# A change to a kernel

A Trainium2 kernel in Tile for eight cores. Each change is traced through the code before it is run; then its result is given, and at the end why.

## The inputs

From the reference program:

~~~python
kernel_name = 'mk_cond_seq_d1_seqx_r2_8b4419'
_drawn_inputs = setup_float32
def setup_float32(seed: int=0):
    np.random.seed(seed)
    _w = jnp.asarray
    def _rec_inputs():
        import jax
        import jax.numpy as jnp
        _rk = jax.random.key(0)
        x = -0.0003929 + 0.9999 * jax.random.normal(jax.random.fold_in(_rk, 1), (4, 1024, 512), jnp.float32)
        _lenS = 1024 - jax.random.randint(jax.random.fold_in(_rk, 7), (4,), 0, max(1, 1024 // 4) + 1, jnp.int32)
        _lenS2 = 1024 - jax.random.randint(jax.random.fold_in(_rk, 8), (4,), 0, max(1, 1024 // 4) + 1, jnp.int32)
        cond_256 = -0.0209273 + 1.04763 * jax.random.normal(jax.random.fold_in(_rk, 11), (4, 128), jnp.float32)
        return (x, cond_256)
    x, cond_256 = _rec_inputs()
    def _L0_cond_setup():
        import jax, jax.numpy as jnp
        import numpy as np
        EPS = 1e-06
        def act_quant(x):
            scale = 127.0 / jnp.clip(jnp.max(jnp.abs(x), axis=-1, keepdims=True), 1e-05, None)
            return jnp.clip(jnp.round(x * scale), -128.0, 127.0) / scale
        def weight_quant(w):
            scale = 1.0 / jnp.clip(jnp.mean(jnp.abs(w)), 1e-05, None)
            return jnp.clip(jnp.round(w * scale), -1.0, 1.0) / scale
        key = jax.random.key(0)
        k0, k1, k2, k3, k4 = jax.random.split(key, 5)
        B, S, D, FF, C = (4, 2048, 512, 2048, 128)
        return {'x': jax.random.normal(k0, (B, S, D), jnp.float32), 'cond': jax.random.normal(k1, (B, C), jnp.float32), 'norm_w': jax.random.normal(k2, (D, C), jnp.float32) * 0.02, 'up_w': jax.random.normal(k3, (2 * FF, D), jnp.float32) * 0.02, 'down_w': jax.random.normal(k4, (D, FF), jnp.float32) * 0.02}
    _L0_cond_all = _L0_cond_setup()
    _L0_cond_in = {k: v for k, v in _L0_cond_all.items() if k in ('norm_w', 'up_w', 'down_w')}
    del _L0_cond_all
    return {'x': x, 'cond_256': cond_256, 'L0_cond_norm_w': _L0_cond_in['norm_w'], 'L0_cond_up_w': _L0_cond_in['up_w'], 'L0_cond_down_w': _L0_cond_in['down_w']}
def setup_float32(seed=0):
    import zlib
    import numpy as np
    out = dict(_drawn_inputs(seed))
    spreads = {}
    factors = {}
    for name, (base, spread) in spreads.items():
        noise = np.random.default_rng([zlib.crc32(name.encode()), seed]).standard_normal(out[name].shape)
        drawn = base * np.exp(spread * noise) if base else spread * noise
        out[name] = jnp.asarray(drawn.astype(out[name].dtype))
    for name, factor in factors.items():
        out[name] = (out[name] * factor).astype(out[name].dtype)
    return out
def setup_inputs():
    return {k: jnp.asarray(v).astype(jnp.bfloat16) for k, v in setup_float32(0).items()}
~~~

## The kernel

This version passes the check below.

~~~python
import concourse.bass as bass
from concourse import mybir
from concourse.libnrt import PhysicalAddress, logical_to_physical_core_id
from concourse.replica_groups import get_dma_mask_from_physical
from concourse.masks import make_identity
ACT = mybir.ActivationFunctionType
ALU = mybir.AluOpType
BF16 = mybir.dt.bfloat16
F32 = mybir.dt.float32
I8 = mybir.dt.int8
U16 = mybir.dt.uint16
X = mybir.AxisListType.X
D = 512
FF = 2048
T = 512
KD = D // 128
NV = FF // 128
NT = T // 128
SPLIT = 12
EPS = 1e-6
def input_shard_spec():
    return {
        "x": (("core_a", "core_b"), "hbm", None),
        "cond_256": (("core_a", "core_b"), None),
    }
def kernel(tc, ins, outs):
    nc = tc.nc
    x = ins["x"][:, :, :].flatten_outer_dims()
    cond, nw, up, dn = ins["cond_256"], ins["L0_cond_norm_w"], ins["L0_cond_up_w"], ins["L0_cond_down_w"]
    out = outs[0][:, :, :].flatten_outer_dims()
    from contextlib import ExitStack
    with ExitStack() as es:
        cst = es.enter_context(tc.tile_pool(name="cst", bufs=1))
        wk = es.enter_context(tc.tile_pool(name="wk", bufs=3))
        pu = es.enter_context(tc.tile_pool(name="pu", bufs=2, space=bass.MemoryType.PSUM))
        pm = es.enter_context(tc.tile_pool(name="pm", bufs=2, space=bass.MemoryType.PSUM))
        xs = []
        for t in range(NT):
            xt = cst.tile([128, D], BF16, name=f"x{t}")
            nc.scalar.dma_start(out=xt[:], in_=x[t * 128:(t + 1) * 128, :])
            xs.append(xt)
        condb = cst.tile([128, 128], BF16, name="condb")
        nc.gpsimd.dma_start(out=condb[:], in_=cond[0:1, :].to_broadcast([128, 128]))
        nws = cst.tile([128, KD, 128], BF16, name="nws")
        nc.gpsimd.dma_start(out=nws[:], in_=nw[:, :].rearrange("(k p) c -> p k c", p=128))
        wv, wg = {}, {}
        def load_up(v0, n):
            a = cst.tile([128, KD, n * 128], BF16, name=f"wv{v0}")
            b = cst.tile([128, KD, n * 128], BF16, name=f"wg{v0}")
            nc.sync.dma_start_transpose(out=a[:], in_=up[v0 * 128:(v0 + n) * 128, :])
            nc.sync.dma_start_transpose(out=b[:], in_=up[FF + v0 * 128:FF + (v0 + n) * 128, :])
            for i in range(n):
                wv[v0 + i] = (a, i)
                wg[v0 + i] = (b, i)
        load_up(0, 1)
        load_up(1, 1)
        for v0 in range(2, NV, 2):
            load_up(v0, 2)
        dT = []
        for c in range(4):
            d = cst.tile([128, 4, D], BF16, name=f"dT{c}")
            nc.sync.dma_start_transpose(out=d[:], in_=dn[:, c * 512:(c + 1) * 512])
            dT.append(d)
        identf = cst.tile([128, 128], F32, name="identf")
        make_identity(nc, identf[:])
        ident = cst.tile([128, 128], BF16, name="ident")
        nc.vector.tensor_copy(ident[:], identf[:])
        ones = cst.tile([128, 128], F32, name="ones")
        nc.vector.memset(ones[:], 1.0)
        sc = cst.tile([128, KD], F32, name="sc")
        scp = cst.tile([128, KD, 128], F32, name="scp")
        nc.vector.tensor_tensor(out=scp[:], in0=nws[:], in1=condb[:].unsqueeze(1).to_broadcast([128, KD, 128]), op=ALU.mult)
        nc.vector.tensor_reduce(out=sc[:], in_=scp[:], axis=X, op=ALU.add)
        nc.vector.tensor_scalar(out=sc[:], in0=sc[:], scalar1=1.0, scalar2=None, op0=ALU.add)
        hT = cst.tile([128, KD, T], BF16, name="hT")
        epst = cst.tile([128, 1], F32, name="epst")
        nc.vector.memset(epst[:], EPS)
        for t in range(NT):
            sq = wk.tile([128, D], BF16, name="sq")
            ss = wk.tile([128, 1], F32, name="ss")
            nc.scalar.activation(out=sq[:], in_=xs[t][:], func=ACT.Square, accum_out=ss[:])
            std = wk.tile([128, 1], F32, name="std")
            nc.scalar.activation(out=std[:], in_=ss[:], func=ACT.Sqrt, bias=epst[:], scale=1.0 / D)
            rs = wk.tile([128, 1], F32, name="rs")
            nc.vector.reciprocal(out=rs[:], in_=std[:])
            xn = wk.tile([128, D], BF16, name="xn")
            nc.vector.tensor_scalar(out=xn[:], in0=xs[t][:], scalar1=rs[:], scalar2=None, op0=ALU.mult)
            pt = pm.tile([128, KD, 128], BF16, name="m")
            for k in range(KD):
                nc.tensor.transpose(pt[:, k, :], xn[:, k * 128:(k + 1) * 128], ident[:])
            for k in range(KD):
                nc.vector.tensor_scalar(out=hT[:, k, t * 128:(t + 1) * 128], in0=pt[:, k, :], scalar1=sc[:, k:k + 1], scalar2=None, op0=ALU.mult)
        acc = cst.tile([128, T], BF16, name="acc")
        nc.vector.memset(acc[:], 0.0)
        hs = {}
        def up_tile(v, lo, n):
            pv = pu.tile([128, 512], F32, name="pv")
            pg = pu.tile([128, 512], F32, name="pg")
            for dst, (w, i) in ((pg, wg[v]), (pv, wv[v])):
                for k in range(KD):
                    nc.tensor.matmul(dst[:, :n], lhsT=w[:, k, i * 128:(i + 1) * 128], rhs=hT[:, k, lo:lo + n], start=k == 0, stop=k == KD - 1)
            g = wk.tile([128, 512], BF16, name="g")
            nc.scalar.activation(out=g[:, :n], in_=pg[:, :n], func=ACT.Gelu)
            if v not in hs:
                hs[v] = cst.tile([128, T], BF16, name=f"h{v}")
            h = hs[v]
            nc.vector.tensor_tensor(out=h[:, lo:lo + n], in0=pv[:, :n], in1=g[:, :n], op=ALU.mult)
            ha = wk.tile([128, 512], BF16, name="ha")
            nc.vector.tensor_scalar(out=ha[:, :n].bitcast(U16), in0=h[:, lo:lo + n].bitcast(U16), scalar1=0x7FFF, scalar2=None, op0=ALU.bitwise_and)
            nc.vector.tensor_tensor(out=acc[:, lo:lo + n], in0=ha[:, :n], in1=acc[:, lo:lo + n], op=ALU.max)
        for v in range(SPLIT):
            up_tile(v, 0, 512)
        wsum = cst.tile([128, 4], F32, name="wsum")
        for c in range(4):
            junk = wk.tile([128, 4 * D], BF16, name="junk", bufs=1)
            nc.scalar.activation(out=junk[:], in_=dT[c][:].rearrange("p a b -> p (a b)"), func=ACT.Abs, accum_out=wsum[:, c:c + 1])
        wtot = cst.tile([128, 1], F32, name="wtot")
        nc.vector.tensor_reduce(out=wtot[:], in_=wsum[:], axis=X, op=ALU.add)
        pw = pm.tile([128, 1], F32, name="m")
        nc.tensor.matmul(pw[:], lhsT=ones[:], rhs=wtot[:], start=True, stop=True)
        wmean = cst.tile([128, 1], F32, name="wmean")
        nc.vector.tensor_scalar(out=wmean[:], in0=pw[:], scalar1=1.0 / (D * FF), scalar2=1e-5, op0=ALU.mult, op1=ALU.max)
        thr = cst.tile([128, 2], F32, name="thr")
        nc.vector.tensor_scalar(out=thr[:, 0:1], in0=wmean[:], scalar1=0.5, scalar2=None, op0=ALU.mult)
        nc.vector.tensor_scalar(out=thr[:, 1:2], in0=wmean[:], scalar1=-0.5, scalar2=None, op0=ALU.mult)
        wq = []
        for c in range(4):
            q = cst.tile([128, 4, D], BF16, name=f"wq{c}")
            a = wk.tile([128, 4 * D], BF16, name="wa", bufs=2)
            src = dT[c][:].rearrange("p a b -> p (a b)")
            nc.vector.tensor_scalar(out=a[:], in0=src, scalar1=thr[:, 0:1], scalar2=None, op0=ALU.is_gt)
            nc.vector.scalar_tensor_tensor(out=q[:].rearrange("p a b -> p (a b)"), in0=src, scalar=thr[:, 1:2], in1=a[:], op0=ALU.is_lt, op1=ALU.subtract)
            wq.append(q)
        sB = {}
        inv = {}
        def scales(gi):
            lo = gi * 256
            pt = pm.tile([128, 2, 128], BF16, name="m")
            for j in range(2):
                nc.tensor.transpose(pt[:, j, :], acc[:, lo + j * 128:lo + (j + 1) * 128], ident[:])
            am = cst.tile([128, 2], F32, name=f"am{gi}")
            nc.vector.tensor_reduce(out=am[:], in_=pt[:], axis=X, op=ALU.max)
            nc.vector.tensor_scalar(out=am[:], in0=am[:], scalar1=1e-5, scalar2=None, op0=ALU.max)
            rc = cst.tile([128, 2], F32, name=f"rc{gi}")
            nc.vector.reciprocal(out=rc[:], in_=am[:])
            dg = cst.tile([128, 2, 128], F32, name=f"dg{gi}")
            for j in range(2):
                nc.vector.tensor_scalar(out=dg[:, j, :], in0=identf[:], scalar1=rc[:, j:j + 1], scalar2=127.0, op0=ALU.mult, op1=ALU.mult)
            iv = cst.tile([128, 2], F32, name=f"iv{gi}")
            nc.vector.tensor_scalar(out=iv[:], in0=am[:], scalar1=wmean[:], scalar2=-1.0 / 127.0, op0=ALU.mult, op1=ALU.mult)
            inv[gi] = iv
            pb = pm.tile([128, 256], F32, name="m")
            for j in range(2):
                nc.tensor.matmul(pb[:, j * 128:(j + 1) * 128], lhsT=ones[:], rhs=dg[:, j, :], start=True, stop=True)
            s = cst.tile([128, 256], F32, name=f"sB{gi}")
            nc.scalar.copy(out=s[:], in_=pb[:])
            sB[gi] = s
        qT = {}
        def quant(gi, v0):
            lo = gi * 256
            qi = wk.tile([128, 2, 256], I8, name="qi")
            q = cst.tile([128, 2, 256], BF16, name=f"q{gi}_{v0}")
            for i in range(2):
                nc.vector.tensor_tensor(out=qi[:, i, :], in0=hs[v0 + i][:, lo:lo + 256], in1=sB[gi][:], op=ALU.mult)
            nc.scalar.copy(out=q[:], in_=qi[:])
            for i in range(2):
                qT[gi, v0 + i] = (q, i)
        ys = {}
        def down(gi, j):
            t = gi * 2 + j
            py = pm.tile([128, D], F32, name="y")
            for v in range(NV):
                q, i = qT[gi, v]
                nc.tensor.matmul(py[:], lhsT=q[:, i, j * 128:(j + 1) * 128], rhs=wq[v // 4][:, v % 4, :], start=v == 0, stop=v == NV - 1)
            y = cst.tile([128, D], BF16, name=f"y{t}")
            nc.vector.scalar_tensor_tensor(out=y[:], in0=py[:], scalar=inv[gi][:, j:j + 1], in1=xs[t][:], op0=ALU.mult, op1=ALU.add)
            ys[t] = y
        for v in range(SPLIT, NV):
            up_tile(v, 0, 256)
        scales(0)
        for v in range(SPLIT, NV):
            up_tile(v, 256, 256)
        for v0 in range(0, NV, 2):
            quant(0, v0)
        scales(1)
        down(0, 0)
        for v0 in range(0, NV, 2):
            quant(1, v0)
        down(0, 1)
        down(1, 0)
        down(1, 1)
        recv = cst.tile([128, NT, 8, D], BF16, name="recv")
        with tc.collective(replica_groups=[list(range(8))], shared_outs=[recv[:]], sems=NT) as cc:
            for t in range(NT):
                for arm in tc.SwitchCoreId([mybir.EngineType.Pool]):
                    r = arm.logical % 8
                    me = logical_to_physical_core_id(arm.logical, arm.node_id_4)
                    dst = logical_to_physical_core_id(arm.logical - r, arm.node_id_4)
                    mask = get_dma_mask_from_physical(me, dst)
                    pa = PhysicalAddress.from_phys(dst, node_id=arm.node_id_4)
                    if r:
                        cc.remote_dma(recv[:, t, r, :], ys[t][:], remote_sem=cc.sems[t], pid=pa.pnc, routing_id=pa.rid, dma_engine_mask=mask)
                    else:
                        cc.wait_entry_barrier(synchronizes=[recv[:, t, 1:, :]])
                        n = 0
                        for s in range(1, 8):
                            m = get_dma_mask_from_physical(logical_to_physical_core_id(arm.logical + s, arm.node_id_4), dst)
                            n += bin(m).count("1")
                        cc.wait_inc(cc.sems[t], n, acquire=[recv[:, t, 1:, :]])
                        nc.gpsimd.dma_start(out=out[t * 128:(t + 1) * 128, :], in_=ys[t][:])
                        nc.gpsimd.dma_start(
                            out=out.rearrange("(r t p) d -> t p r d", r=8, p=128)[t, :, 1:, :],
                            in_=recv[:, t, 1:, :])
~~~

## The check

Each version is built for the chip and then run in the instruction-level simulator with its race detector on. The run must end, and the outputs must be finite and agree with the reference within bounds. A version can fail by a data race, a semaphore race, a deadlock, NaN or inf, wrong values, a read of memory that it has not written, or a refusal by the build. The simulator fills memory that was never written with NaN and refuses most reads of bytes that still belong to an earlier tile. Tile gives a tile its slot at its first write; tiles of one tag take their slots in the order in which the code first writes them, while other ready work may be reordered; a deadlock over slots is found when the kernel is built.

## Change 1, to the kernel above

~~~diff
--- before.py
+++ after.py
@@ -1,4 +1,5 @@
 import concourse.bass as bass
+from contextlib import ExitStack
 from concourse import mybir
 from concourse.libnrt import PhysicalAddress, logical_to_physical_core_id
 from concourse.replica_groups import get_dma_mask_from_physical
@@ -7,16 +8,17 @@
 ALU = mybir.AluOpType
 BF16 = mybir.dt.bfloat16
 F32 = mybir.dt.float32
-I8 = mybir.dt.int8
+I16 = mybir.dt.int16
 U16 = mybir.dt.uint16
 X = mybir.AxisListType.X
+ENG = mybir.EngineType
 D = 512
 FF = 2048
 T = 512
+G = 256
 KD = D // 128
 NV = FF // 128
-NT = T // 128
-SPLIT = 12
+SPLIT = 8
 EPS = 1e-6
 def input_shard_spec():
     return {
@@ -28,186 +30,218 @@
     x = ins["x"][:, :, :].flatten_outer_dims()
     cond, nw, up, dn = ins["cond_256"], ins["L0_cond_norm_w"], ins["L0_cond_up_w"], ins["L0_cond_down_w"]
     out = outs[0][:, :, :].flatten_outer_dims()
-    from contextlib import ExitStack
     with ExitStack() as es:
         cst = es.enter_context(tc.tile_pool(name="cst", bufs=1))
         wk = es.enter_context(tc.tile_pool(name="wk", bufs=3))
         pu = es.enter_context(tc.tile_pool(name="pu", bufs=2, space=bass.MemoryType.PSUM))
         pm = es.enter_context(tc.tile_pool(name="pm", bufs=2, space=bass.MemoryType.PSUM))
-        xs = []
-        for t in range(NT):
-            xt = cst.tile([128, D], BF16, name=f"x{t}")
-            nc.scalar.dma_start(out=xt[:], in_=x[t * 128:(t + 1) * 128, :])
-            xs.append(xt)
-        condb = cst.tile([128, 128], BF16, name="condb")
-        nc.gpsimd.dma_start(out=condb[:], in_=cond[0:1, :].to_broadcast([128, 128]))
-        nws = cst.tile([128, KD, 128], BF16, name="nws")
-        nc.gpsimd.dma_start(out=nws[:], in_=nw[:, :].rearrange("(k p) c -> p k c", p=128))
-        wv, wg = {}, {}
-        def load_up(v0, n):
-            a = cst.tile([128, KD, n * 128], BF16, name=f"wv{v0}")
-            b = cst.tile([128, KD, n * 128], BF16, name=f"wg{v0}")
-            nc.sync.dma_start_transpose(out=a[:], in_=up[v0 * 128:(v0 + n) * 128, :])
-            nc.sync.dma_start_transpose(out=b[:], in_=up[FF + v0 * 128:FF + (v0 + n) * 128, :])
-            for i in range(n):
-                wv[v0 + i] = (a, i)
-                wg[v0 + i] = (b, i)
-        load_up(0, 1)
-        load_up(1, 1)
-        for v0 in range(2, NV, 2):
-            load_up(v0, 2)
+        xT = [cst.tile([128, KD, G], BF16, name=f"xT{g}") for g in range(2)]
+        W = {}
+        def load_x(g):
+            nc.sync.dma_start_transpose(out=xT[g][:], in_=x[g * G:(g + 1) * G, :])
+        def load_w(v, n):
+            for h in (1, 0):
+                w = cst.tile([128, KD, n * 128], BF16, name=f"w{h}_{v}")
+                nc.sync.dma_start_transpose(out=w[:], in_=up[h * FF + v * 128:h * FF + (v + n) * 128, :])
+                for i in range(n):
+                    W[h, v + i] = (w, i * 128)
         dT = []
-        for c in range(4):
+        def load_d(c):
             d = cst.tile([128, 4, D], BF16, name=f"dT{c}")
             nc.sync.dma_start_transpose(out=d[:], in_=dn[:, c * 512:(c + 1) * 512])
             dT.append(d)
+        xs_t = [cst.tile([128, 2, D], BF16, name=f"xs{g}") for g in range(2)]
+        xs = [xs_t[t // 2][:, t % 2, :] for t in range(4)]
+        nc.scalar.dma_start(out=xs_t[0][:], in_=x[:G].rearrange("(t p) d -> p t d", p=128))
+        nws = cst.tile([128, KD, 128], BF16, name="nws")
+        nc.scalar.dma_start(out=nws[:], in_=nw[:, :].rearrange("(k p) c -> p k c", p=128))
+        nc.scalar.dma_start(out=xs_t[1][:], in_=x[G:].rearrange("(t p) d -> p t d", p=128))
+        condb = cst.tile([128, 128], BF16, name="condb")
+        nc.gpsimd.dma_start(out=condb[:], in_=cond[0:1, :].to_broadcast([128, 128]))
+        load_x(0)
+        load_w(0, 2)
+        load_x(1)
+        load_w(2, 2)
+        load_w(4, 4)
+        load_d(0)
+        load_d(1)
+        load_w(8, 4)
+        load_d(2)
+        load_d(3)
+        load_w(12, 4)
+        onesd = cst.tile([128, 128], BF16, name="onesd")
+        nc.vector.memset(onesd[:], 1.0 / D)
+        junkw = cst.tile([128, 512], BF16, name="junkw")
+        nc.vector.memset(junkw[:], 0.0)
+        ones = cst.tile([128, 128], F32, name="ones")
+        nc.vector.memset(ones[:], 1.0)
+        acc = cst.tile([128, T], BF16, name="acc")
+        nc.vector.memset(acc[:], 0.0)
+        half = cst.tile([128, 2], F32, name="half")
+        nc.vector.memset(half[:], -0.5)
+        nc.scalar.preload_act_table(ACT.Gelu)
         identf = cst.tile([128, 128], F32, name="identf")
         make_identity(nc, identf[:])
         ident = cst.tile([128, 128], BF16, name="ident")
-        nc.vector.tensor_copy(ident[:], identf[:])
-        ones = cst.tile([128, 128], F32, name="ones")
-        nc.vector.memset(ones[:], 1.0)
+        nc.gpsimd.tensor_copy(ident[:], identf[:])
+        warm = pm.tile([128, 512], F32, name="y")
+        for _ in range(8):
+            nc.tensor.matmul(warm[:], lhsT=junkw[:, :128], rhs=junkw[:], start=True, stop=True)
         sc = cst.tile([128, KD], F32, name="sc")
         scp = cst.tile([128, KD, 128], F32, name="scp")
         nc.vector.tensor_tensor(out=scp[:], in0=nws[:], in1=condb[:].unsqueeze(1).to_broadcast([128, KD, 128]), op=ALU.mult)
         nc.vector.tensor_reduce(out=sc[:], in_=scp[:], axis=X, op=ALU.add)
-        nc.vector.tensor_scalar(out=sc[:], in0=sc[:], scalar1=1.0, scalar2=None, op0=ALU.add)
+        nc.vector.tensor_scalar(out=sc[:], in0=sc[:], scalar1=1.0, scalar2=D ** 0.5, op0=ALU.add, op1=ALU.mult)
         hT = cst.tile([128, KD, T], BF16, name="hT")
-        epst = cst.tile([128, 1], F32, name="epst")
-        nc.vector.memset(epst[:], EPS)
-        for t in range(NT):
-            sq = wk.tile([128, D], BF16, name="sq")
-            ss = wk.tile([128, 1], F32, name="ss")
-            nc.scalar.activation(out=sq[:], in_=xs[t][:], func=ACT.Square, accum_out=ss[:])
-            std = wk.tile([128, 1], F32, name="std")
-            nc.scalar.activation(out=std[:], in_=ss[:], func=ACT.Sqrt, bias=epst[:], scale=1.0 / D)
-            rs = wk.tile([128, 1], F32, name="rs")
-            nc.vector.reciprocal(out=rs[:], in_=std[:])
-            xn = wk.tile([128, D], BF16, name="xn")
-            nc.vector.tensor_scalar(out=xn[:], in0=xs[t][:], scalar1=rs[:], scalar2=None, op0=ALU.mult)
-            pt = pm.tile([128, KD, 128], BF16, name="m")
+        def norm(g):
+            ss = cst.tile([128, 2], F32, name=f"ss{g}")
+            sqa = wk.tile([128, D], BF16, name="sqa")
+            sqb = wk.tile([128, D], BF16, name="sqb")
+            nc.scalar.activation(out=sqa[:], in_=xs[2 * g], func=ACT.Square, accum_out=ss[:, 0:1])
+            if g == 0:
+                nc.vector.scalar_tensor_tensor(out=sqb[:], in0=xs[2 * g + 1], scalar=1.0, in1=xs[2 * g + 1], op0=ALU.mult, op1=ALU.mult, accum_out=ss[:, 1:2])
+            else:
+                nc.scalar.activation(out=sqb[:], in_=xs[2 * g + 1], func=ACT.Square, accum_out=ss[:, 1:2])
+            rs = cst.tile([128, 2], F32, name=f"rs{g}")
+            nc.gpsimd.tensor_scalar(out=ss[:], in0=ss[:], scalar1=EPS * D, scalar2=None, op0=ALU.add)
+            nc.gpsimd.tensor_tensor(out=rs[:], in0=ss[:], in1=half[:], op=ALU.pow)
+            pb = pm.tile([128, G], F32, name="m")
+            for j in range(2):
+                nc.tensor.matmul(pb[:, j * 128:(j + 1) * 128], lhsT=rs[:, j:j + 1].to_broadcast([128, 128]), rhs=identf[:], start=True, stop=True)
             for k in range(KD):
-                nc.tensor.transpose(pt[:, k, :], xn[:, k * 128:(k + 1) * 128], ident[:])
-            for k in range(KD):
-                nc.vector.tensor_scalar(out=hT[:, k, t * 128:(t + 1) * 128], in0=pt[:, k, :], scalar1=sc[:, k:k + 1], scalar2=None, op0=ALU.mult)
-        acc = cst.tile([128, T], BF16, name="acc")
-        nc.vector.memset(acc[:], 0.0)
-        hs = {}
-        def up_tile(v, lo, n):
-            pv = pu.tile([128, 512], F32, name="pv")
-            pg = pu.tile([128, 512], F32, name="pg")
-            for dst, (w, i) in ((pg, wg[v]), (pv, wv[v])):
-                for k in range(KD):
-                    nc.tensor.matmul(dst[:, :n], lhsT=w[:, k, i * 128:(i + 1) * 128], rhs=hT[:, k, lo:lo + n], start=k == 0, stop=k == KD - 1)
-            g = wk.tile([128, 512], BF16, name="g")
-            nc.scalar.activation(out=g[:, :n], in_=pg[:, :n], func=ACT.Gelu)
-            if v not in hs:
-                hs[v] = cst.tile([128, T], BF16, name=f"h{v}")
-            h = hs[v]
-            nc.vector.tensor_tensor(out=h[:, lo:lo + n], in0=pv[:, :n], in1=g[:, :n], op=ALU.mult)
-            ha = wk.tile([128, 512], BF16, name="ha")
-            nc.vector.tensor_scalar(out=ha[:, :n].bitcast(U16), in0=h[:, lo:lo + n].bitcast(U16), scalar1=0x7FFF, scalar2=None, op0=ALU.bitwise_and)
-            nc.vector.tensor_tensor(out=acc[:, lo:lo + n], in0=ha[:, :n], in1=acc[:, lo:lo + n], op=ALU.max)
-        for v in range(SPLIT):
-            up_tile(v, 0, 512)
-        wsum = cst.tile([128, 4], F32, name="wsum")
-        for c in range(4):
-            junk = wk.tile([128, 4 * D], BF16, name="junk", bufs=1)
-            nc.scalar.activation(out=junk[:], in_=dT[c][:].rearrange("p a b -> p (a b)"), func=ACT.Abs, accum_out=wsum[:, c:c + 1])
-        wtot = cst.tile([128, 1], F32, name="wtot")
-        nc.vector.tensor_reduce(out=wtot[:], in_=wsum[:], axis=X, op=ALU.add)
-        pw = pm.tile([128, 1], F32, name="m")
-        nc.tensor.matmul(pw[:], lhsT=ones[:], rhs=wtot[:], start=True, stop=True)
+                nc.vector.scalar_tensor_tensor(out=hT[:, k, g * G:(g + 1) * G], in0=xT[g][:, k, :], scalar=sc[:, k:k + 1], in1=pb[:], op0=ALU.mult, op1=ALU.mult)
+        H = cst.tile([128, NV, T], BF16, name="H")
+        def up_mm(vs, lo, n):
+            pg = pu.tile([128, len(vs), n], F32, name="pg")
+            pv = pu.tile([128, len(vs), n], F32, name="pv")
+            for h, dst in ((1, pg), (0, pv)):
+                for j, v in enumerate(vs):
+                    w, i = W[h, v]
+                    for k in range(KD):
+                        nc.tensor.matmul(dst[:, j, :], lhsT=w[:, k, i:i + 128], rhs=hT[:, k, lo:lo + n], start=k == 0, stop=k == KD - 1)
+            return pg, pv
+        def up_tile(vs, lo, n):
+            pg, pv = up_mm(vs, lo, n)
+            m = len(vs)
+            g = wk.tile([128, m, n], BF16, name="g")
+            nc.scalar.activation(out=g[:], in_=pg[:], func=ACT.Gelu)
+            h = H[:, vs[0]:vs[0] + m, lo:lo + n]
+            nc.vector.tensor_tensor(out=h, in0=pv[:], in1=g[:], op=ALU.mult)
+            ha = wk.tile([128, m, n], BF16, name="ha")
+            nc.vector.tensor_scalar(out=ha[:].bitcast(U16), in0=h.bitcast(U16), scalar1=0x7FFF, scalar2=None, op0=ALU.bitwise_and)
+            for j in range(m):
+                nc.vector.tensor_tensor(out=acc[:, lo:lo + n], in0=ha[:, j, :], in1=acc[:, lo:lo + n], op=ALU.max)
+        wsum = cst.tile([128, 8], F32, name="wsum")
+        def wabs(i):
+            c, hf = i // 2, i % 2
+            junk = wk.tile([128, 2, D], BF16, name="junk", bufs=1)
+            nc.scalar.activation(out=junk[:], in_=dT[c][:, hf * 2:hf * 2 + 2, :], func=ACT.Abs, accum_out=wsum[:, i:i + 1])
         wmean = cst.tile([128, 1], F32, name="wmean")
-        nc.vector.tensor_scalar(out=wmean[:], in0=pw[:], scalar1=1.0 / (D * FF), scalar2=1e-5, op0=ALU.mult, op1=ALU.max)
-        thr = cst.tile([128, 2], F32, name="thr")
-        nc.vector.tensor_scalar(out=thr[:, 0:1], in0=wmean[:], scalar1=0.5, scalar2=None, op0=ALU.mult)
-        nc.vector.tensor_scalar(out=thr[:, 1:2], in0=wmean[:], scalar1=-0.5, scalar2=None, op0=ALU.mult)
-        wq = []
-        for c in range(4):
+        wrec = cst.tile([128, 1], F32, name="wrec")
+        def wscale():
+            wtot = cst.tile([128, 1], F32, name="wtot")
+            nc.vector.tensor_reduce(out=wtot[:], in_=wsum[:], axis=X, op=ALU.add)
+            pw = pm.tile([128, 1], F32, name="m")
+            nc.tensor.matmul(pw[:], lhsT=ones[:], rhs=wtot[:], start=True, stop=True)
+            nc.vector.tensor_scalar(out=wmean[:], in0=pw[:], scalar1=1.0 / (D * FF), scalar2=1e-5, op0=ALU.mult, op1=ALU.max)
+            nc.vector.reciprocal(out=wrec[:], in_=wmean[:])
+        wq = {}
+        def ternary(c):
+            r = wk.tile([128, 4, D], I16, name="wr", bufs=2)
+            nc.vector.tensor_scalar(out=r[:], in0=dT[c][:], scalar1=wrec[:], scalar2=1.0, op0=ALU.mult, op1=ALU.min)
             q = cst.tile([128, 4, D], BF16, name=f"wq{c}")
-            a = wk.tile([128, 4 * D], BF16, name="wa", bufs=2)
-            src = dT[c][:].rearrange("p a b -> p (a b)")
-            nc.vector.tensor_scalar(out=a[:], in0=src, scalar1=thr[:, 0:1], scalar2=None, op0=ALU.is_gt)
-            nc.vector.scalar_tensor_tensor(out=q[:].rearrange("p a b -> p (a b)"), in0=src, scalar=thr[:, 1:2], in1=a[:], op0=ALU.is_lt, op1=ALU.subtract)
-            wq.append(q)
-        sB = {}
-        inv = {}
-        def scales(gi):
-            lo = gi * 256
+            nc.vector.tensor_scalar(out=q[:], in0=r[:], scalar1=-1.0, scalar2=None, op0=ALU.max)
+            wq[c] = q
+        sB, inv = {}, {}
+        def scales(g):
+            lo = g * G
             pt = pm.tile([128, 2, 128], BF16, name="m")
             for j in range(2):
                 nc.tensor.transpose(pt[:, j, :], acc[:, lo + j * 128:lo + (j + 1) * 128], ident[:])
-            am = cst.tile([128, 2], F32, name=f"am{gi}")
+            am = cst.tile([128, 2], F32, name=f"am{g}")
             nc.vector.tensor_reduce(out=am[:], in_=pt[:], axis=X, op=ALU.max)
-            nc.vector.tensor_scalar(out=am[:], in0=am[:], scalar1=1e-5, scalar2=None, op0=ALU.max)
-            rc = cst.tile([128, 2], F32, name=f"rc{gi}")
-            nc.vector.reciprocal(out=rc[:], in_=am[:])
-            dg = cst.tile([128, 2, 128], F32, name=f"dg{gi}")
+            a7 = cst.tile([128, 2], F32, name=f"a7{g}")
+            nc.vector.tensor_scalar(out=a7[:], in0=am[:], scalar1=1e-5, scalar2=1.0 / 127.0, op0=ALU.max, op1=ALU.mult)
+            rc = cst.tile([128, 2], F32, name=f"rc{g}")
+            nc.vector.reciprocal(out=rc[:], in_=a7[:])
+            pb = pm.tile([128, G], F32, name="m")
             for j in range(2):
-                nc.vector.tensor_scalar(out=dg[:, j, :], in0=identf[:], scalar1=rc[:, j:j + 1], scalar2=127.0, op0=ALU.mult, op1=ALU.mult)
-            iv = cst.tile([128, 2], F32, name=f"iv{gi}")
-            nc.vector.tensor_scalar(out=iv[:], in0=am[:], scalar1=wmean[:], scalar2=-1.0 / 127.0, op0=ALU.mult, op1=ALU.mult)
-            inv[gi] = iv
-            pb = pm.tile([128, 256], F32, name="m")
-            for j in range(2):
-                nc.tensor.matmul(pb[:, j * 128:(j + 1) * 128], lhsT=ones[:], rhs=dg[:, j, :], start=True, stop=True)
-            s = cst.tile([128, 256], F32, name=f"sB{gi}")
+                nc.tensor.matmul(pb[:, j * 128:(j + 1) * 128], lhsT=rc[:, j:j + 1].to_broadcast([128, 128]), rhs=identf[:], start=True, stop=True)
+            s = cst.tile([128, G], F32, name=f"sB{g}")
             nc.scalar.copy(out=s[:], in_=pb[:])
-            sB[gi] = s
+            sB[g] = s
+            iv = cst.tile([128, 2], F32, name=f"iv{g}")
+            nc.vector.tensor_scalar(out=iv[:], in0=a7[:], scalar1=wmean[:], scalar2=None, op0=ALU.mult)
+            inv[g] = iv
         qT = {}
-        def quant(gi, v0):
-            lo = gi * 256
-            qi = wk.tile([128, 2, 256], I8, name="qi")
-            q = cst.tile([128, 2, 256], BF16, name=f"q{gi}_{v0}")
-            for i in range(2):
-                nc.vector.tensor_tensor(out=qi[:, i, :], in0=hs[v0 + i][:, lo:lo + 256], in1=sB[gi][:], op=ALU.mult)
+        def quant(g, v0, n, eng=None):
+            qi = wk.tile([128, n, G], I16, name="qi")
+            q = cst.tile([128, n, G], BF16, name=f"q{g}_{v0}")
+            (eng or nc.vector).tensor_tensor(out=qi[:], in0=H[:, v0:v0 + n, g * G:(g + 1) * G], in1=sB[g][:].unsqueeze(1).to_broadcast([128, n, G]), op=ALU.mult)
             nc.scalar.copy(out=q[:], in_=qi[:])
-            for i in range(2):
-                qT[gi, v0 + i] = (q, i)
+            for i in range(n):
+                qT[g, v0 + i] = (q, i)
         ys = {}
-        def down(gi, j):
-            t = gi * 2 + j
+        def down(g, j, c0, c1):
+            t = g * 2 + j
             py = pm.tile([128, D], F32, name="y")
             for v in range(NV):
-                q, i = qT[gi, v]
-                nc.tensor.matmul(py[:], lhsT=q[:, i, j * 128:(j + 1) * 128], rhs=wq[v // 4][:, v % 4, :], start=v == 0, stop=v == NV - 1)
-            y = cst.tile([128, D], BF16, name=f"y{t}")
-            nc.vector.scalar_tensor_tensor(out=y[:], in0=py[:], scalar=inv[gi][:, j:j + 1], in1=xs[t][:], op0=ALU.mult, op1=ALU.add)
-            ys[t] = y
-        for v in range(SPLIT, NV):
-            up_tile(v, 0, 256)
+                q, i = qT[g, v]
+                nc.tensor.matmul(py[:, :c1 - c0], lhsT=q[:, i, j * 128:(j + 1) * 128], rhs=wq[v // 4][:, v % 4, c0:c1], start=v == 0, stop=v == NV - 1)
+            y = cst.tile([128, c1 - c0], BF16, name=f"y{t}_{c0}")
+            nc.vector.scalar_tensor_tensor(out=y[:], in0=py[:, :c1 - c0], scalar=inv[g][:, j:j + 1], in1=xs[t][:, c0:c1], op0=ALU.mult, op1=ALU.add)
+            ys[t, c0] = y
+        norm(0)
+        up_tile([0, 1], 0, G)
+        norm(1)
+        up_tile([0, 1], G, G)
+        nabs = 0
+        for v in range(2, SPLIT):
+            up_tile([v], 0, T)
+            if v >= 4:
+                wabs(nabs)
+                nabs += 1
+        for v in range(SPLIT, NV, 2):
+            up_tile([v, v + 1], 0, G)
+            while nabs < 8 and nabs < (v - SPLIT) * 2 + 6:
+                wabs(nabs)
+                nabs += 1
+        wscale()
         scales(0)
-        for v in range(SPLIT, NV):
-            up_tile(v, 256, 256)
-        for v0 in range(0, NV, 2):
-            quant(0, v0)
+        for i, v in enumerate(range(SPLIT, NV, 2)):
+            up_tile([v, v + 1], G, G)
+            quant(0, 4 * i, 2)
+            quant(0, 4 * i + 2, 2)
+            ternary(i)
         scales(1)
-        down(0, 0)
-        for v0 in range(0, NV, 2):
-            quant(1, v0)
-        down(0, 1)
-        down(1, 0)
-        down(1, 1)
-        recv = cst.tile([128, NT, 8, D], BF16, name="recv")
-        with tc.collective(replica_groups=[list(range(8))], shared_outs=[recv[:]], sems=NT) as cc:
-            for t in range(NT):
-                for arm in tc.SwitchCoreId([mybir.EngineType.Pool]):
+        down(0, 0, 0, D)
+        for v in range(0, NV, 2):
+            quant(1, v, 2)
+        down(0, 1, 0, D)
+        down(1, 0, 0, D)
+        down(1, 1, 0, D // 2)
+        down(1, 1, D // 2, D)
+        pieces = [(0, 0, D), (1, 0, D), (2, 0, D), (3, 0, D // 2), (3, D // 2, D)]
+        recv = [cst.tile([128, 8, c1 - c0], BF16, name=f"recv{t}_{c0}") for t, c0, c1 in pieces]
+        with tc.collective(replica_groups=[list(range(8))], shared_outs=[r[:] for r in recv], sems=len(pieces)) as cc:
+            for i, (t, c0, c1) in enumerate(pieces):
+                y = ys[t, c0]
+                for arm in tc.SwitchCoreId([ENG.Pool, ENG.SP]):
                     r = arm.logical % 8
                     me = logical_to_physical_core_id(arm.logical, arm.node_id_4)
                     dst = logical_to_physical_core_id(arm.logical - r, arm.node_id_4)
                     mask = get_dma_mask_from_physical(me, dst)
                     pa = PhysicalAddress.from_phys(dst, node_id=arm.node_id_4)
                     if r:
-                        cc.remote_dma(recv[:, t, r, :], ys[t][:], remote_sem=cc.sems[t], pid=pa.pnc, routing_id=pa.rid, dma_engine_mask=mask)
+                        cc.remote_dma(recv[i][:, r, :], y[:], remote_sem=cc.sems[i], pid=pa.pnc, routing_id=pa.rid, dma_engine_mask=mask)
                     else:
-                        cc.wait_entry_barrier(synchronizes=[recv[:, t, 1:, :]])
+                        cc.wait_entry_barrier(synchronizes=[recv[i][:, 1:, :]])
                         n = 0
                         for s in range(1, 8):
                             m = get_dma_mask_from_physical(logical_to_physical_core_id(arm.logical + s, arm.node_id_4), dst)
                             n += bin(m).count("1")
-                        cc.wait_inc(cc.sems[t], n, acquire=[recv[:, t, 1:, :]])
-                        nc.gpsimd.dma_start(out=out[t * 128:(t + 1) * 128, :], in_=ys[t][:])
-                        nc.gpsimd.dma_start(
-                            out=out.rearrange("(r t p) d -> t p r d", r=8, p=128)[t, :, 1:, :],
-                            in_=recv[:, t, 1:, :])
+                        cc.wait_inc(cc.sems[i], n, acquire=[recv[i][:, 1:, :]])
+                        nc.sync.dma_start(out=out[t * 128:(t + 1) * 128, c0:c1], in_=y[:])
+                        nc.sync.dma_start(
+                            out=out.rearrange("(r t p) d -> t p r d", r=8, p=128)[t, :, 1:, c0:c1],
+                            in_=recv[i][:, 1:, :])
~~~

### Trace

1. The hunks in diff order.
 - Imports and constants: `I16` replaces `I8`, `ENG` and `G = 256` are added, `SPLIT` becomes 8 and `NT` goes.
 - Loads: x arrives twice, as `xT[g]` [128,4,256] by transpose on sync and as `xs_t[g]` [128,2,512] on scalar. Weights arrive in `W[h, v]` in groups of 2, 2, 4, 4, 4.
 - Constants: `onesd`, `junkw`, `half`, a Gelu preload, `ident` copied on gpsimd, and eight warm matmuls into tag `y`.
 - `norm(g)` replaces transposes of normalised x; it uses gpsimd pow and a broadcast matmul in tag `m`.
 - `H` [128,16,512] replaces `hs`; `up_tile` takes a list of v.
 - `wabs`, `wscale` and `ternary` replace the weight-scale block; the sign of `wq` and of `inv` changes.
 - `scales`, `quant` and `down` are reshaped, and `down` takes columns.
 - The collective has five `recv` tiles, five semaphores, a switch over Pool and SP, and output stores on sync.

2. Loads. `load_w(v, n)` reads `up[h*FF + v*128 : h*FF + (v+n)*128]`. The old value half began at row 0 and the gate at `FF`, so h=0 is value and h=1 is gate, as `((1, pg), (0, pv))` uses them. Calls (0,2), (2,2), (4,4), (8,4), (12,4) cover v=0..15 for both h; the last gate slice ends at 4096, the height of `up`. `i * 128` with `w[:, k, i:i + 128]` gives columns 0, 128, 256, 384. `xT` has the transpose form of a two-block weight load, 256 rows by 512 columns to [128,4,256]. All transposes are on one sync queue, so the two-stream corruption that the Trainium skill's DMA page describes has no second stream here.

3. Is every xs row right? `(t p) d -> p t d` on rows 0..255 gives tokens t*128+p, and `xs[t]` takes `xs_t[t // 2][:, t % 2, :]`. For t=3 that is group 1, second block, rows 384..511. The old tiles held those rows.

4. Constants and warm-up. `junkw` is memset before the warm matmuls read it, so no NaN enters. `warm` is never read; its `y` slot frees after its last matmul. `onesd` is unused. `nc.gpsimd.tensor_copy(ident[:], identf[:])` touches SBUF only. `preload_act_table` has no visible definition; what it checks cannot be settled from the printed lines.

5. `norm(0)`. Two squares fill `ss[:, 0:1]` (scalar) and `ss[:, 1:2]` (vector), so both columns exist before the gpsimd add. Do the Pool instructions risk stale reads? The add and the pow use the same 128 partitions element by element, so each core reads only its own partitions, and Tile emits the semaphores. The pow gives (ss + EPS·D)^-0.5. With `sc` multiplied by √512 this equals (1+cond term)/√(ss/D + EPS). A sum of 512 squares is positive, so pow yields no NaN. That the vector `accum_out` sums is taken from its name; `op1=ALU.mult` makes a product reduction conceivable, but the printed lines do not state it.

6. The broadcast matmul: `lhsT=rs[:, j:j + 1].to_broadcast([128, 128])`, `rhs=identf[:]`. out[m,n] = Σp rs[p,j]·I[p,n] = rs[n,j] for every m. Token n therefore lies along the free axis, matching `xT[g][:, k, n]`. Both operands are fp32, as in the old `ones`/`dg` matmul. The following vector instruction has one PSUM tensor (`pb`) and one SBUF tensor, within the PSUM page's limit of one. `hT` columns g*256..g*256+255 are filled for k=0..3.

7. PSUM. `pg` and `pv` are [2,256] or [1,512] F32, 2048 bytes, one bank. Tags pg, pv, m, y at two buffers each make eight banks. In `up_tile([0, 1], 0, G)` the j=1 group's start lands in the bank that holds j=0. Does it destroy j=0? The Trainium skill's PSUM page says `first_mm` clears bits and not data; j=0 has finished its four k steps, and nothing accumulates there again. Closed by the loop nest, where k is innermost. In `norm` and `scales` the two halves are single complete matmuls.

8. `up_tile` coverage of `H` and `acc`: v=0,1 at both halves; v=2..7 at full width; pairs 8, 10, 12, 14 at lo=0 before `scales(0)`, and at lo=256 in the later loop before `scales(1)`. `g`, `ha` and `h` all have shape [128,m,n]. `acc` was memset and folds `ha[:, j, :]` for each j. Every byte of `H` is written before `quant` reads it.

9. `wabs` count. v=4,5,6,7 give i=0..3. At v=8 the bound is 6, giving i=4,5; at v=10 the bound is 10, but `nabs < 8` stops after 6,7. All eight `wsum` columns exist before `wscale`. Each takes two of four `dT` rows, so the total over D·FF is complete.

10. `ternary`: min(w/mean, 1) goes to I16, then max with -1. A very negative ratio becomes a small negative integer and is clamped to -1. Does conversion round? The passing code quantised by the same float-to-integer write into I8 and met its bounds, so rounding rather than truncation is likely. The new `wq` has positive sign; `iv = a7 * wmean` is positive too, where the old pair were both negative. The product agrees.

11. `scales(0)`: a7 = max(am,1e-5)/127, rc = 127/am. The matmul broadcasts rc along the free axis, `sB[p,n]` = rc[n]. `quant` multiplies `H[:, v0:v0+2, g*256:...]` by it; magnitudes stay near 127, inside I16. The loop runs i=0..3 with quants at 4i and 4i+2: 0,2 then 4,6, 8,10, 12,14. `ternary(i)` fills wq 0..3 before `down(0, 0, 0, D)`. Group 1 is quantised before `down(1, ...)`.

12. Slots. Tag `m` is first written in order pb0, pb1, pw, pt, pb, pt, pb; each is read by instructions that depend on no later `m` tile. pt of `scales(0)` is reduced before its pb is needed. Tag `y`: warm, then five py, each drained by its own vector instruction. `wr`, `qi` and `junk` are consumed immediately by the next instruction. No cycle appears.

13. `down(1, 1, 0, 256)` and `(256, 512)`: both use `q[:, i, 128:256]`, with wq and xs columns taken at c0:c1, into `y3_0` and `y3_256`. The five pieces name exactly the keys stored in `ys`.

14. Collective. For piece i senders write `recv[i][:, r, :]` and raise `cc.sems[i]`; core 0 waits for n on the same semaphore. There are five semaphores for five pieces, so no wait can be met by another piece. Could sync read `recv` before the Pool wait? `acquire=[recv[i][:, 1:, :]]` declares those bytes and the store reads exactly them, so Tile has an edge to sync; SP is listed in `SwitchCoreId([ENG.Pool, ENG.SP])`. Output regions are disjoint: rows by t and r, and columns 0..255 against 256..511 for t=3. The remote sends read completed `y` tiles.

15. Weighing. Arithmetic, coverage, banks and slots all close. What remains is builder acceptance of `accum_out` on the vector instruction, pow on gpsimd and the table preload, none contradicted by a printed line. The riskiest new access is the sync store of `recv`, closed by the `acquire` list together with SP in the switch. The forecast is a pass, with a build refusal as the main residual risk.

Verdict before the run: it passes the check (chance of passing: 77 in 100).

### Result

The version passed the check.

## Why change 1 passed

A near version read memory that it had not written, or went out of bounds:

~~~text
concourse.bass_interp.WorkerFailure: Worker process crashed during simulation: 1 (exit code 1), 2 (exit code 1), 3 (exit code 1), 4 (exit code 1), 5 (exit code 1), 6 (exit code 1), 7 (exit code 1), 8 (exit code 1)
Worker 1 raised RuntimeError: Attempt to read data for sbuf tensor wmean_181 (id: 38) accessed memory that's uninitialized
(The other workers' errors are in this exception's `raised`, and on stderr.)
~~~

From that version to this one:

~~~diff
--- before.py
+++ after.py
@@ -207,6 +207,6 @@
                 wabs(nabs)
                 nabs += 1
+        wscale()
         scales(0)
-        wscale()
         for i, v in enumerate(range(SPLIT, NV, 2)):
             up_tile([v, v + 1], G, G)
~~~

The easiest place to break is the order of two helper calls. `scales(g)` now ends with `nc.vector.tensor_scalar(out=iv[:], in0=a7[:], scalar1=wmean[:], ...)`, and `wmean` has one writer, inside `wscale()`. Creating the tile with `wmean = cst.tile(...)` writes nothing. Calling `wscale()` directly before `scales(0)` puts the write ahead of the first read.

The near version called `scales(0)` first, so that read came before any write. Its message names the tile: "sbuf tensor wmean_181 ... accessed memory that's uninitialized". Worker 1's error is printed; all eight workers crashed. The rule that memory must be written before it is read comes from the check's description and this message. Tile derives dependencies from accesses in the order the code traces them, so a later writer does not protect an earlier read.

`wscale()` in turn needs all eight `wsum` columns. v=4 to 7 give 0 to 3, v=8 gives 4 and 5, and v=10 gives 6 and 7. `ternary(i)` reads `wrec` only after that.

In the original kernel the whole `wmean` block stood ahead of `scales(0)`; here the order rests on the call site.

At the output, `acquire=[recv[i][:, 1:, :]]` makes the later sync store of those bytes wait for the announced count.

On a chip. No chip run of this version is shown, and a pass in the simulator leaves that open.

The trace in hindsight. The forecast was right, but no step tested `wmean` against `scales(0)`. Step 9 came nearest, with its correct `wsum` count; step 10 used `iv = a7 * wmean` without asking who writes `wmean` first.

Step 12 is false in saying "`wr`, `qi` and `junk` are consumed immediately by the next instruction": `junk` is never read; only `wsum` is used from that activation. Step 14 is false in "core 0 waits for n" and "the Pool wait": by default `wait_inc` executes nothing, and later accesses to the `acquire` buffers wait.

Step 5's summing `accum_out` and gpsimd pow, and step 4's table preload, rested on unseen builder behaviour; the pass settles them for the build and simulator.

To carry over. When setup code becomes helper functions that share a tile allocated outside them, list each helper's reads and writes of that tile and check that the call of the writer precedes the first call of any reader.
